# A change to a kernel

A Trainium2 kernel in raw Bass. Each change is traced through the code before it is run; then its result is given, and at the end why.

## The inputs

From the reference program:

~~~python
kernel_name = 'mk_xattn_ffn_d1_seqx_r2_2a6144'
~~~

The reference program's inputs, by name, type and shape:

~~~text
x: float32 [1, 4096, 512]
ctx_1024: float32 [1, 3202, 512]
L0_xattn_Wk: float32 [512, 512]
L0_xattn_Wv: float32 [512, 512]
L0_xattn_bv: float32 [512]
L0_xattn_Wq: float32 [512, 512]
L0_xattn_bq: float32 [512]
L0_xattn_Wo: float32 [512, 512]
L0_xattn_bo: float32 [512]
L0_ffn_w_router: float32 [512, 16]
L0_ffn_w_fc: float32 [16, 512, 256]
L0_ffn_w_gate: float32 [16, 512, 256]
L0_ffn_w_proj: float32 [16, 256, 512]
~~~

## The kernel

This version passes the check below. Parts that the changes do not touch are left out, as marked.

~~~python
from contextlib import ExitStack
import concourse.bass as bass
from concourse import mybir
ALU = mybir.AluOpType
ACT = mybir.ActivationFunctionType
AX_X = mybir.AxisListType.X
F32, F16, BF16, I32 = mybir.dt.float32, mybir.dt.float16, mybir.dt.bfloat16, mybir.dt.int32
P = 128
EPS = 1e-5
XN_S = 2.0 ** 10
W_S = 2.0 ** 10
CTX_S = 2.0 ** 7
Q_S = 2.0 ** 7
# ... lines 14 to 16 left out
def three_passes(pe, out, stationary, moving, first, last):
    s_hi, s_lo = stationary
    m_hi, m_lo = moving
    pe.matmul(out, s_hi, m_hi, start=first, stop=False)
    pe.matmul(out, s_hi, m_lo, start=False, stop=False)
    return pe.matmul(out, s_lo, m_hi, start=False, stop=last)
def build(nc, x, ctx_in, Wk, Wv, bv, Wq, bq, Wo, bo, w_router, w_fc, w_gate, w_proj, out):
    _, T, D = x.shape
    S = ctx_in.shape[1]
    E, _, H = w_fc.shape
    KT = D // P
    NT = T // P
    G4 = 4
    NG = NT // G4
    NK = S // P
    TAIL = S - NK * P
    CAP = 2 * T // E
# ... lines 34 to 36 left out
    ctx2 = ctx_in.rearrange("a s d -> (a s) d")
    out_t = out.rearrange("a (n p) d -> (a n) p d", p=P)
    q_dram = nc.dram_tensor("q_dram", [NT, KT, P, 2 * P], F16, kind="Internal").ap()
    x1_dram = nc.dram_tensor("x1_dram", [NT, P, D], F32, kind="Internal").ap()
    rows_dram = nc.dram_tensor("rows_dram", [T, 2 * D], F16, kind="Internal").ap()
    TW = 16
    tbl_dram = nc.dram_tensor("tbl_dram", [2 * E * CAP, TW], F32, kind="Internal").ap()
    eo_dram = nc.dram_tensor("eo_dram", [E * CAP, D], F32, kind="Internal").ap()
    with ExitStack() as whole:
        def sem(name):
            return whole.enter_context(nc.semaphore(name))
        def sb(name, shape, dt, ctx=whole):
            return ctx.enter_context(nc.sbuf_tensor(name, shape, dt))
        ident = sb("ident", [P, P], F32)
# ... lines 51 to 53 left out
        bo_row = sb("bo_row", [P, D], F32)
# ... lines 55 to 60 left out
        s_const = sem("s_const")
        with ExitStack() as attn:
# ... lines 63 to 69 stand in the diff
    return nc
def setup(nc, v):
    sb, sem = v["sb"], v["sem"]
    x_t, ctx2, q_dram, tbl_dram, TW = (v[n] for n in ("x_t", "ctx2", "q_dram", "tbl_dram", "TW"))
# ... lines 74 to 80 stand in the diff
        c_raw = sb("c_raw", [P, 3, D], F32, c)
        xnT = sb("xnT", [P, 2, KT, 2, G4 * P], F16, c)
# ... lines 83 to 105 stand in the diff
        s_x = [sem(f"s_x{i}") for i in range(G4)]
        s_c = [sem(f"s_c{i}") for i in range(3)]
        s_tail = sem("s_tail")
        s_zero = sem("s_zero")
# ... lines 110 to 116 left out
        xT_lo = sem("xT_lo")
# ... lines 118 to 123 stand in the diff
        qb_pe = sem("qb_pe")
        qb_ready = sem("qb_ready")
        q_f_ready = sem("q_f_ready")
# ... lines 127 to 129 left out
        wo_pe = sem("wo_pe")
        wo_sb = sem("wo_sb")
        bvb = sem("bvb")
        bo_pe = sem("bo_pe")
# ... lines 134 to 140 stand in the diff
            @block.sync
            def _(sp):
                def load_x(n, k):
# ... lines 144 to 153 stand in the diff
                    sp.wait_ge(q_hi, G4 * g + k + 1)
                    sp.wait_ge(q_lo, G4 * g + k + 1)
                    sp.dma_start(q_dram[bass.ds(g * G4, G4), k].rearrange("j p c -> p j c"),
# ... lines 157 to 159 left out
                    load_x(n, n % G4)
# ... lines 161 to 180 stand in the diff
                    sp.wait_ge(q_out[i], 16 * NG * 2)
            @block.gpsimd
            def _(pool):
                pool.memset(ident[:], 0.0).then_inc(s_const, 1)
                pool.memset(nhalf[:], -0.5).then_inc(s_const, 1)
                pool.memset(eps_c[:], EPS).then_inc(s_const, 1)
                pool.memset(ones[:], 1.0).then_inc(s_const, 1)
                pool.memset(zrow[:], 0.0).then_inc(s_zr, 1)
# ... lines 189 to 192 left out
                pool.tensor_copy(ident16[:], ident[:]).then_inc(s_const, 1)
# ... lines 194 to 198 left out
                def q_low(g, k):
                    pool.wait_ge(q_hi, G4 * g + k + 1)
                    pool.tensor_tensor(q_st[:, k % 2, :, 1, :], q_f[:, k % 2].rearrange("p (j c) -> p j c", c=P),
                                       q_st[:, k % 2, :, 0, :], ALU.subtract).then_inc(q_lo, 1)
                for n in range(2 * G4):
                    deviation(n)
                def step(g, more_x):
                    for k in range(G4):
                        if more_x:
                            deviation(G4 * (g + 2) + k)
                        q_low(g, k)
# ... lines 210 to 212 left out
                step(NG - 1, False)
            @block.scalar
            def _(act):
# ... lines 216 to 226 stand in the diff
                    act.activation(out, bank[4 + u % 2][:], ACT.Copy, scale=W_S).then_inc(mm_hi, 1)
                def xT_high(g, k, b):
                    act.wait_ge(xT_pe, G4 * g + k + 1)
# ... lines 230 to 283 stand in the diff
                def stats(n, k, s_load):
# ... lines 285 to 288 left out
                def normed(n, k):
                    dve.wait_ge(rstd_ready, n + 1)
                    dve.tensor_scalar(xs[:, k, :], x_raw[:, k, :], mv[:, 0:1], rstd[:],
                                      ALU.subtract, ALU.mult).then_inc(xs_ready, 1)
                def xT_low(g, k, b):
                    dve.wait_ge(xT_hi, G4 * g + k + 1)
                    dve.scalar_tensor_tensor(out=xnT[:, b, :, 1, k * P:(k + 1) * P],
# ... lines 296 to 307 stand in the diff
                                             op0=ALU.mult, op1=ALU.subtract).then_inc(c_lo, 1)
                def q_high(g, k):
                    wait_for(dve, q_out[k % 2], 16 * (2 * g + k // 2))
                    dve.wait_ge(q_f_ready, G4 * g + k + 1)
                    dve.tensor_copy(q_st[:, k % 2, :, 0, :],
                                    q_f[:, k % 2].rearrange("p (j c) -> p j c", c=P)).then_inc(q_hi, 1)
                def product_low(u, out, hi, n_hi):
                    dve.wait_ge(mm_hi, n_hi)
                    dve.scalar_tensor_tensor(out=out, in0=bank[4 + u % 2][:], scalar=W_S, in1=hi,
                                             op0=ALU.mult, op1=ALU.subtract).then_inc(mm_free, 1)
# ... lines 318 to 331 stand in the diff
                            stats(G4 * (g + 2) + k, k, 16 * (g + 3))
                        if more:
# ... lines 334 to 339 stand in the diff
                step(0, 0, True, True)
                with dve.Fori(1, NG - 3, 2) as g:
                    step(g, 1, True, True)
                    step(g + 1, 0, True, True)
                step(NG - 3, 1, True, True)
                step(NG - 2, 0, True, False)
                step(NG - 1, 1, False, False)
# ... lines 347 to 362 stand in the diff
                def xT(g, k):
                    pe.wait_ge(xs_ready, G4 * g + k + 1)
                    if not isinstance(g, int) or G4 * g + k >= 2:
                        pe.wait_ge(xT_lo, G4 * g + k - 1)
                    for t in range(KT):
                        last = pe.transpose(bank[k % 2][:, t * P:(t + 1) * P], xs[:, k, t * P:(t + 1) * P], ident[:])
# ... lines 369 to 375 stand in the diff
                def q_mm(g, k, b):
                    if k == 0:
                        pe.wait_ge(xT_lo, G4 * (g + 1))
                    if k >= 2 or not isinstance(g, int) or g > 0:
                        pe.wait_ge(q_f_ready, G4 * g + k - 1)
                    for t in range(KT):
                        last = three_passes(pe, bank[4 + k % 2][:],
# ... lines 383 to 459 stand in the diff
def attend(nc, v):
    sb, sem = v["sb"], v["sem"]
    x_t, q_dram, x1_dram, rows_dram, w_router = (v[n] for n in ("x_t", "q_dram", "x1_dram", "rows_dram", "w_router"))
# ... lines 463 to 469 stand in the diff
    width = [min(512, S - 512 * c) for c in range(NCH)]
    tiles = [min(4, NK - 4 * b) for b in range(NB)]
    SKIP = float(1 << 20)
    with ExitStack() as c_:
        def buf(name, shape, dt):
            return sb(name, shape, dt, c_)
        qt = buf("qt", [P, KT, 2 * P], F16)
        s_sb = buf("s_sb", [P, S], F32)
        p_sb = buf("p_sb", [P, S], F32)
        pT = buf("pT", [P, NK, 2, P], F16)
        mxc = buf("mxc", [P, NCH], F32)
# ... lines 481 to 492 stand in the diff
        xs2 = buf("xs2", [P, D], F32)
        row16 = buf("row16", [P, 2 * D], F16)
# ... lines 495 to 510 left out
        before = buf("before", [P, P], BF16)
# ... lines 512 to 524 left out
        acc = c_.enter_context(nc.psum_tensor("acc", [P, 512], F32))
        ps_t = c_.enter_context(nc.psum_tensor("ps_t", [P, 512], F32))
        ps_m = c_.enter_context(nc.psum_tensor("ps_m", [P, 512], F32))
# ... lines 528 to 535 left out
        t_pe = sem("t_pe")
# ... lines 537 to 547 stand in the diff
        x1_out = sem("x1_out")
# ... lines 549 to 555 left out
        xT_ev = sem("xT_ev")
# ... lines 557 to 560 left out
        idx_rdy = sem("idx_rdy")
# ... lines 562 to 565 left out
        with nc.Block() as block:
# ... lines 567 to 583 left out
                def step(t, post, more):
                    if more:
                        sp.wait_ge(sc_pe, NCH * (t + 2))
                        load_q(t + 2)
                    if post:
                        store_x1(t - 1)
                        store_rows(t - 1)
                    sp.wait_ge(xb_rdy, t + 1)
                    if more or post:
                        load_x(t + 1)
# ... lines 594 to 640 left out
                def step(t):
                    deviation(t - 1)
                    add_bias(t)
                    scatter(t - 1)
# ... lines 645 to 652 left out
            def _(act):
                def high(t, b):
                    n = tiles[b]
                    act.wait_ge(t_pe, NB * t + b + 1)
                    act.activation(pT[:, 4 * b:4 * b + n, 0, :], pt[b % 2][:, 0:n * P].rearrange("p (j c) -> p j c", c=P),
                                   ACT.Copy).then_inc(pt_hi, 1)
                def exponentials(t):
                    act.wait_ge(bias_rdy, t + 1)
                    if not isinstance(t, int) or t > 0:
                        act.wait_ge(t_pe, NB * t)
# ... lines 663 to 671 stand in the diff
                    act.activation(row16[:, 0:D], xs2[:], ACT.Copy, scale=XN_S).then_inc(xs_hi, 1)
                def xT_copy(t):
                    act.wait_ge(xT_pe2, t + 1)
                    act.activation(xT2[:], ps_t[:].rearrange("p (j c) -> p j c", c=P), ACT.Copy).then_inc(xT_ev, 1)
                def router_sum(t):
                    act.wait_ge(oh_rdy, t + 1)
                    act.activation(rex[:], lg[:], ACT.Exp, bias=negm[:],
# ... lines 679 to 696 stand in the diff
                step(0, False, True)
                step(1, True, True)
# ... lines 699 to 705 stand in the diff
                act.wait_ge(rx_done, NT)
            @block.vector
            def _(dve):
                def evacuate(t, c):
# ... lines 710 to 712 left out
                    dve.tensor_scalar(s_sb[:, 512 * c:512 * c + width[c]], sc[c % 3][:, 0:width[c]], 1.0, None,
                                      ALU.mult, ALU.max, accum_out=mxc[:, c:c + 1]).then_inc(sc_ev, 1)
                def bias(t):
# ... lines 716 to 718 left out
                    dve.tensor_scalar(negb[:], mx[:], -SM / (CTX_S * Q_S), PR_LN * LN2,
# ... lines 720 to 728 stand in the diff
                def low(t, b):
                    n = tiles[b]
                    dve.wait_ge(pt_hi, NB * t + b + 1)
                    if b == NB - 1:
# ... lines 733 to 751 stand in the diff
                    dve.drain()
                    dve.bn_aggr(mv[:], st6[:]).then_inc(mv_rdy, 1)
                def normed(t):
                    dve.wait_ge(rs_rdy, t + 1)
                    dve.tensor_scalar(xs2[:], x1[:], mv[:, 0:1], rstd[:], ALU.subtract, ALU.mult).then_inc(xs_rdy, 1)
                def rows_low(t):
                    dve.wait_ge(xs_hi, t + 1)
                    dve.scalar_tensor_tensor(out=row16[:, D:2 * D], in0=xs2[:], scalar=XN_S, in1=row16[:, 0:D],
                                             op0=ALU.mult, op1=ALU.subtract).then_inc(xs_lo, 1)
# ... lines 761 to 769 left out
                def route(t):
# ... lines 771 to 783 left out
                def place(t):
# ... lines 785 to 795 left out
                    dve.tensor_scalar(ic[:], ib[:], float(CAP), SKIP, ALU.is_ge, ALU.mult)
                    dve.tensor_tensor(ib[:], ib[:], sg[:], ALU.mult)
                    dve.drain()
# ... lines 799 to 830 stand in the diff
                bias(0)
                step(0, False, True)
                step(1, True, True)
# ... lines 834 to 841 stand in the diff
                route(NT - 1)
                place(NT - 1)
                dve.wait_ge(tot_pe, 1)
                dve.tensor_copy(tot1[:], ps_t[:, 0:E]).then_inc(tot_rdy, 1)
            @block.tensor
            def _(pe):
# ... lines 848 to 857 left out
                def transposed(t, b):
                    wait_for(pe, pt_lo, NB * t if b < 2 else NB * t + b - 1)
# ... lines 860 to 864 left out
                    if b == NB - 1:
                        pe.wait_ge(tail_rdy, t + 1)
                        last = pe.transpose(pt[b % 2][0:3 * TAIL, P:2 * P], tail3[:].rearrange("p a k -> p (a k)"), ident[:])
# ... lines 868 to 874 stand in the diff
                        three_passes(pe, acc[:], (pT[:, k, 0, :], pT[:, k, 1, :]), (vv[:, k, 0, :], vv[:, k, 1, :]),
# ... lines 876 to 894 stand in the diff
                        last = pe.transpose(ps_t[:, k * P:(k + 1) * P], xs2[:, k * P:(k + 1) * P], ident[:])
# ... lines 896 to 901 stand in the diff
                def places(t):
                    pe.wait_ge(oh_rdy, t + 1)
                    pe.matmul(ps_m[:, 0:2 * E], before[:], oh[:].rearrange("p k e -> p (k e)"), start=True, stop=False)
                    pe.matmul(ps_m[:, 0:2 * E], ones_b[:], acc_oh[:].rearrange("p k e -> p (k e)"),
                              start=False, stop=True).then_inc(pos_pe, 1)
# ... lines 907 to 929 stand in the diff
                for c in range(NCH):
                    scores(0, c)
                step(0, False, True)
                step(1, True, True)
# ... lines 934 to 941 stand in the diff
                pe.wait_ge(idx_rdy, NT)
                pe.matmul(ps_t[:, 0:E], ones_b[:], acc_oh[:, 0, :], start=True, stop=True).then_inc(tot_pe, 1)
def experts(nc, v):
    sb, sem = v["sb"], v["sem"]
    w_fc, w_gate, w_proj, out_t = (v[n] for n in ("w_fc", "w_gate", "w_proj", "out_t"))
    x1_dram, rows_dram, eo_dram = (v[n] for n in ("x1_dram", "rows_dram", "eo_dram"))
    tbl_dram, TW, T, ident = v["tbl_dram"], v["TW"], v["T"], v["ident"]
    D, KT, NT, E, CAP, H = (v[n] for n in ("D", "KT", "NT", "E", "CAP", "H"))
# ... lines 950 to 954 left out
    with ExitStack() as c_:
        def buf(name, shape, dt):
            return sb(name, shape, dt, c_)
# ... lines 958 to 972 left out
        xT = buf("xTe", [P, KT, 2, CAP], F16)
# ... lines 974 to 1013 left out
        with nc.Block() as block:
# ... lines 1015 to 1032 left out
                def step(e, before, more_gf, more_p):
                    if more_gf:
                        sp.wait_ge(wgl, 2 * (e + 2))
                        load_gf(e + 2)
                    if before:
                        for j in range(J):
                            store(e - 1, j)
                    if more_p:
                        sp.wait_ge(wpl, e + 1)
                        load_p(e + 1)
# ... lines 1043 to 1133 left out
            def _(dve):
# ... lines 1135 to 1211 left out
                with dve.Fori(0, NT // (PER * SETS)) as m:
                    for i in range(SETS):
# ... lines 1214 to 1217 left out
                        for q in range(2):
                            for j in range(PER):
                                y = x1s[:, bass.ds(PER * n + j, 1), :].rearrange("p a d -> p (a d)")
                                last = dve.scalar_tensor_tensor(out=y, in0=got[:, i, 2 * j + q, :],
# ... lines 1222 to 1262 left out
                def step(e, b, before, more):
                    for u in range(4):
                        up(e, u, b)
                    if more:
                        for j in range(J):
                            rows_T(e + 1, j)
                    if before:
                        for j in range(J):
                            down(e - 1, j, 1 - b)
# ... lines 1272 to 1305 left out
~~~

## The check

Each version is built for the chip and then run in the instruction-level simulator with its race detector on. The run must end, and the outputs must be finite and agree with the reference within bounds. A version can fail by a data race, a semaphore race, a deadlock, NaN or inf, wrong values, a read of memory that it has not written, or a refusal by the build. The simulator fills memory that was never written with NaN and refuses most reads of bytes that still belong to an earlier tile. The race detector takes semaphore waits and drains, with what follows from them, as order. Queue order serves between TensorE's matmuls and transposes, except in the row-tile case below; on another engine it does not order a compute instruction's write after an earlier compute instruction's read, whatever the distance. It also counts as data races, when nothing orders them, two engines on one PSUM bank and 32-partition quadrant, reads included; two matmuls from different row tiles of one tiling mode into one bank and quadrant; and two Pool instructions in which different Q7 cores both read or both write the same 16 partitions, the cores being counted from each operand's start partition. A wait on an engine's compute instruction covers its earlier compute instructions. Most reads of SBUF or PSUM bytes last written under another tensor's name are refused, padding included.

## Change 1, to the kernel above

~~~diff
--- before.py
+++ after.py
@@ -63,7 +63,6 @@
             kT = sb("kT", [P, KT, 2, S], F16, attn)
             vv = sb("vv", [P, NK, 2, D], F16, attn)
             v_tail = sb("v_tail", [3 * TAIL, D], F16, attn)
-            g_w = sb("g_w", [P, KT, 2, D], F16, attn)
             setup(nc, locals())
             attend(nc, locals())
         experts(nc, locals())
@@ -74,7 +73,7 @@
     Wk, Wv, bv, Wq, bq, Wo, bo = (v[n] for n in ("Wk", "Wv", "bv", "Wq", "bq", "Wo", "bo"))
     D, S, KT, NT, G4, NG, NK, TAIL, E, CAP = (v[n] for n in ("D", "S", "KT", "NT", "G4", "NG", "NK", "TAIL", "E", "CAP"))
     ident, ident16, nhalf, eps_c, bo_row, s_const = (v[n] for n in ("ident", "ident16", "nhalf", "eps_c", "bo_row", "s_const"))
-    kT, vv, v_tail, g_w = v["kT"], v["vv"], v["v_tail"], v["g_w"]
+    kT, vv, v_tail = v["kT"], v["vv"], v["v_tail"]
     with ExitStack() as c:
         x_raw = sb("x_raw", [P, G4, D], F32, c)
         xs = sb("xs", [P, G4, D], F32, c)
@@ -83,23 +82,26 @@
         q_f = sb("q_f", [P, 2, G4 * P], F32, c)
         q_st = sb("q_st", [P, 2, G4, 2, P], F16, c)
         m_w = sb("m_w", [P, KT, 2, D], F16, c)
+        g_w = sb("g_w", [P, KT, 2, D], F16, c)
         w_a = sb("w_a", [P, KT, D], F32, c)
         w_b = sb("w_b", [P, KT, D], F32, c)
+        w_c = sb("w_c", [P, KT, D], F32, c)
         woT = sb("woT", [P, KT, D], F32, c)
         bq_c = sb("bq_c", [P, KT], F32, c)
         bv_c = sb("bv_c", [P, KT], F32, c)
         bo_1 = sb("bo_1", [1, D], F32, c)
         ones = sb("ones", [P, P], F32, c)
-        bv_b = sb("bv_b", [P, KT, P], F32, c)
+        bv_b = q_f[:, 0, :].rearrange("p (k c) -> p k c", c=P)
         qb = sb("qb", [P, KT], F32, c)
         st6 = sb("st6", [P, 6], F32, c)
         mv = sb("mv", [P, 2], F32, c)
         var_e = sb("var_e", [P, 1], F32, c)
         rstd = sb("rstd", [P, 1], F32, c)
-        zrow = sb("zrow", [P, E * CAP * TW // P], F32, c)
-        tail_f = sb("tail_f", [3 * TAIL, D], F32, c)
-        tail_hi = sb("tail_hi", [3 * TAIL, D], F16, c)
-        tail_lo = sb("tail_lo", [3 * TAIL, D], F16, c)
+        ZW = E * CAP * TW // P // 4
+        zrow = sb("zrow", [P, ZW], F32, c)
+        tail_f = sb("tail_f", [TAIL, D], F32, c)
+        tail_hi = sb("tail_hi", [TAIL, D], F16, c)
+        tail_lo = sb("tail_lo", [TAIL, D], F16, c)
         bank = [c.enter_context(nc.psum_tensor(f"bank{i}", [P, 512], F32)) for i in range(8)]
         s_w = [sem(f"s_w{i}") for i in range(4)]
         s_b = sem("s_b")
@@ -118,6 +120,9 @@
         c_pe = sem("c_pe")
         c_hi = sem("c_hi")
         c_lo = sem("c_lo")
+        v_pe = sem("v_pe")
+        v_hi = sem("v_hi")
+        v_lo = sem("v_lo")
         mm_pe = sem("mm_pe")
         mm_hi = sem("mm_hi")
         mm_free = sem("mm_free")
@@ -134,7 +139,7 @@
         bo_done = sem("bo_done")
         tail_step = sem("tail_step")
         kt_pe = sem("kt_pe")
-        kt_hi = sem("kt_hi")
+        kt_hi, kt_lo = sem("kt_hi"), sem("kt_lo")
         s_vt = sem("s_vt")
         w_free = sem("w_free")
         with nc.Block() as block:
@@ -144,10 +149,13 @@
                     sp.dma_start(x_raw[:, k, :], x_t[n, :, :]).then_inc(s_x[k], 16)
                 def load_c(n, j):
                     sp.dma_start(c_raw[:, j, :], ctx2[bass.ds(n * P, P), :]).then_inc(s_c[j], 16)
-                sp.dma_start(w_a[:], Wq.rearrange("(k p) d -> p k d", p=P)).then_inc(s_w[0], 16)
-                sp.dma_start(w_b[:], Wk.rearrange("(k p) d -> p k d", p=P)).then_inc(s_w[1], 16)
+                sp.dma_start(w_b[:], Wo.rearrange("(k p) d -> p k d", p=P)).then_inc(s_w[0], 16)
+                sp.dma_start(w_a[:], Wv.rearrange("(k p) d -> p k d", p=P)).then_inc(s_w[1], 16)
                 for k in range(G4):
                     load_x(k, k)
+                sp.dma_start(w_c[:], Wk.rearrange("(k p) d -> p k d", p=P)).then_inc(s_w[2], 16)
+                sp.wait_ge(wo_pe, KT)
+                sp.dma_start(w_b[:], Wq.rearrange("(k p) d -> p k d", p=P)).then_inc(s_w[3], 16)
                 for j in range(3):
                     load_c(j, j)
                 def store_q(g, k):
@@ -161,20 +169,17 @@
                 def step(g, more_x, more_c):
                     for k in range(G4):
                         if more_c and k < 3:
-                            sp.wait_ge(c_lo, 3 * g + k + 1)
+                            sp.wait_ge(c_pe, 3 * g + k + 1)
                             load_c(3 * (g + 1) + k, k)
                         store_q(g, k)
                         if more_x:
                             sp.wait_ge(xs_ready, G4 * (g + 2) + k + 1)
                             load_x(G4 * (g + 3) + k, k)
-                sp.wait_ge(qb_pe, 1)
-                sp.dma_start(w_a[:], Wv.rearrange("(k p) d -> p k d", p=P)).then_inc(s_w[2], 16)
-                sp.dma_start(w_b[:], Wo.rearrange("(k p) d -> p k d", p=P)).then_inc(s_w[3], 16)
                 with sp.Fori(0, NG - 3) as g:
                     step(g, True, True)
                 step(NG - 3, False, True)
                 step(NG - 2, False, True)
-                sp.wait_ge(c_lo, 3 * (NG - 1) + 1)
+                sp.wait_ge(c_pe, 3 * (NG - 1) + 1)
                 load_c(NK - 1, 0)
                 step(NG - 1, False, False)
                 for i in range(2):
@@ -216,11 +221,11 @@
                 act.dma_start(bq_c[:], bq.rearrange("(k p) -> p k", p=P), allow_slow_non_contiguous=True).then_inc(s_b, 16)
                 act.dma_start(bv_c[:], bv.rearrange("(k p) -> p k", p=P), allow_slow_non_contiguous=True).then_inc(s_b, 16)
                 act.dma_start(bo_1[:], bo.rearrange("(a d) -> a d", a=1)).then_inc(s_b, 16)
-                for i in range(3):
-                    act.dma_start(tail_f[TAIL * i:TAIL * (i + 1), :], ctx2[NK * P:S, :]).then_inc(s_tail, 16)
+                act.dma_start(tail_f[:], ctx2[NK * P:S, :]).then_inc(s_tail, 16)
                 act.wait_ge(s_zr, 1)
-                for h in range(2):
-                    act.dma_start(tbl_dram[h * E * CAP:(h + 1) * E * CAP].rearrange("(p r) c -> p (r c)", p=P),
+                n_zero = P * ZW // TW
+                for h in range(8):
+                    act.dma_start(tbl_dram[h * n_zero:(h + 1) * n_zero].rearrange("(p r) c -> p (r c)", p=P),
                                   zrow[:]).then_inc(s_zero, 16)
                 def product_high(u, out):
                     act.wait_ge(mm_pe, u + 1)
@@ -230,54 +235,61 @@
                     act.activation(xnT[:, b, :, 0, k * P:(k + 1) * P],
                                    bank[k % 2][:].rearrange("p (t c) -> p t c", c=P), ACT.Copy,
                                    scale=XN_S).then_inc(xT_hi, 1)
-                def ctx_high(n, j, g1):
-                    act.wait_ge(s_c[j], 16 * g1)
-                    act.activation(vv[:, bass.ds(n, 1), 0, :].rearrange("p a d -> p (a d)"), c_raw[:, j, :],
-                                   ACT.Copy, scale=CTX_S).then_inc(c_hi, 1)
+                def values_high(n, j):
+                    act.wait_ge(v_pe, n + 1)
+                    act.activation(vv[:, bass.ds(n, 1), 0, :].rearrange("p a d -> p (a d)"), bank[6 + j % 2][:],
+                                   ACT.Copy, scale=1.0 / W_S).then_inc(v_hi, 1)
+                def ctx_high(n, j):
                     act.wait_ge(c_pe, n + 1)
                     act.activation(kT[:, :, 0, bass.ds(n * P, P)],
                                    bank[2 + j % 2][:].rearrange("p (t c) -> p t c", c=P),
                                    ACT.Copy, scale=CTX_S).then_inc(c_hi, 1)
                 def q_float(g, k):
-                    act.wait_ge(mm_pe, KT + G4 * g + k + 1)
+                    act.wait_ge(mm_pe, 2 * KT + G4 * g + k + 1)
                     if k >= 2 or not isinstance(g, int) or g > 0:
                         act.wait_ge(q_lo, G4 * g + k - 1)
                     act.activation(q_f[:, k % 2], bank[4 + k % 2][:], ACT.Identity, bias=qb[:, k:k + 1],
                                    scale=Q_S / (XN_S * W_S)).then_inc(q_f_ready, 1)
-                for k in range(G4):
+                for u in range(KT):
+                    act.wait_ge(wo_pe, u + 1)
+                    act.activation(woT[:, u, :], bank[2 + u % 2][:], ACT.Copy).then_inc(wo_sb, 1)
+                for k in range(2):
                     xT_high(0, k, 0)
                 for u in range(KT):
-                    product_high(u, m_w[:, u, 0, :])
+                    product_high(u, g_w[:, u, 0, :])
+                for k in range(2, G4):
+                    xT_high(0, k, 0)
+                act.wait_ge(bo_pe, 1)
+                act.activation(bo_row[:], bank[6][:], ACT.Copy).then_inc(bo_done, 1)
+                for u in range(KT):
+                    product_high(KT + u, m_w[:, u, 0, :])
                 act.wait_ge(qb_ready, 1)
                 def step(g, b, more):
                     for k in range(G4):
                         if more:
                             xT_high(g + 1, k, 1 - b)
                         if k < 3:
-                            ctx_high(3 * g + k, k, g + 1)
+                            ctx_high(3 * g + k, k)
+                        if k > 0:
+                            values_high(3 * g + k - 1, k - 1)
                         q_float(g, k)
                 step(0, 0, True)
                 with act.Fori(1, NG - 1, 2) as g:
                     step(g, 1, True)
                     step(g + 1, 0, True)
                 step(NG - 1, 1, False)
-                ctx_high(NK - 1, 0, NG + 1)
+                ctx_high(NK - 1, 0)
                 act.wait_ge(kt_pe, 1)
-                act.activation(kT[:, :, 0, NK * P:S], bank[7][:, 0:KT * TAIL].rearrange("p (t c) -> p t c", c=TAIL),
+                act.activation(kT[:, :, 0, NK * P:S], bank[3][:, 0:KT * TAIL].rearrange("p (t c) -> p t c", c=TAIL),
                                ACT.Copy, scale=CTX_S).then_inc(kt_hi, 1)
-                for u in range(KT):
-                    act.wait_ge(wo_pe, u + 1)
-                    act.activation(woT[:, u, :], bank[u % 2][:], ACT.Copy).then_inc(wo_sb, 1)
-                for u in range(KT):
-                    act.wait_ge(mm_pe, KT + NT + u + 1)
-                    act.activation(g_w[:, u, 0, :], bank[4 + u % 2][:], ACT.Copy, scale=W_S).then_inc(mm_hi, 1)
-                act.wait_ge(bo_pe, 1)
-                act.activation(bo_row[:], bank[6][:], ACT.Copy).then_inc(bo_done, 1)
+                values_high(NK - 1, 0)
+                act.wait_ge(v_pe, NK + 1)
+                act.activation(tail_hi[:], bank[7][0:TAIL, :], ACT.Copy, scale=1.0 / W_S).then_inc(tail_step, 1)
                 act.wait_ge(tail_step, 2)
-                act.dma_start(v_tail[0:2 * TAIL, :], tail_hi[0:2 * TAIL, :]).then_inc(s_vt, 16)
-                act.dma_start(v_tail[2 * TAIL:3 * TAIL, :], tail_lo[2 * TAIL:3 * TAIL, :]).then_inc(s_vt, 16)
-                act.wait_ge(s_vt, 32)
-                act.wait_ge(s_zero, 32)
+                for i, part in enumerate((tail_hi, tail_hi, tail_lo)):
+                    act.dma_start(v_tail[TAIL * i:TAIL * (i + 1), :], part[:]).then_inc(s_vt, 16)
+                act.wait_ge(s_vt, 48)
+                act.wait_ge(s_zero, 16 * 8)
                 act.wait_ge(bo_done, 1)
             @block.vector
             def _(dve):
@@ -296,12 +308,14 @@
                                              in0=bank[k % 2][:].rearrange("p (t c) -> p t c", c=P), scalar=XN_S,
                                              in1=xnT[:, b, :, 0, k * P:(k + 1) * P],
                                              op0=ALU.mult, op1=ALU.subtract).then_inc(xT_lo, 1)
+                def values_low(n, j):
+                    dve.wait_ge(v_hi, n + 1)
+                    dve.scalar_tensor_tensor(out=vv[:, bass.ds(n, 1), 1, :].rearrange("p a d -> p (a d)"),
+                                             in0=bank[6 + j % 2][:], scalar=1.0 / W_S,
+                                             in1=vv[:, bass.ds(n, 1), 0, :].rearrange("p a d -> p (a d)"),
+                                             op0=ALU.mult, op1=ALU.subtract).then_inc(v_lo, 1)
                 def ctx_low(n, j):
-                    dve.wait_ge(c_hi, 2 * n + 2)
-                    dve.scalar_tensor_tensor(out=vv[:, bass.ds(n, 1), 1, :].rearrange("p a d -> p (a d)"),
-                                             in0=c_raw[:, j, :], scalar=CTX_S,
-                                             in1=vv[:, bass.ds(n, 1), 0, :].rearrange("p a d -> p (a d)"),
-                                             op0=ALU.mult, op1=ALU.subtract)
+                    dve.wait_ge(c_hi, n + 1)
                     dve.scalar_tensor_tensor(out=kT[:, :, 1, bass.ds(n * P, P)],
                                              in0=bank[2 + j % 2][:].rearrange("p (t c) -> p t c", c=P), scalar=CTX_S,
                                              in1=kT[:, :, 0, bass.ds(n * P, P)],
@@ -318,14 +332,22 @@
                 for k in range(G4):
                     stats(k, k, 16)
                     normed(k, k)
+                dve.wait_ge(s_b, 48)
+                for k in range(KT):
+                    dve.tensor_scalar(bv_b[:, k, :], ones[:], bv_c[:, k:k + 1], None, ALU.mult).then_inc(bvb, 1)
+                for k in range(2):
+                    xT_low(0, k, 0)
+                for u in range(KT):
+                    product_low(u, g_w[:, u, 1, :], g_w[:, u, 0, :], u + 1)
+                for k in range(2, G4):
+                    xT_low(0, k, 0)
                 for k in range(G4):
-                    xT_low(0, k, 0)
                     stats(G4 + k, k, 32)
                     normed(G4 + k, k)
                 for u in range(KT):
-                    product_low(u, m_w[:, u, 1, :], m_w[:, u, 0, :], u + 1)
+                    product_low(u, m_w[:, u, 1, :], m_w[:, u, 0, :], KT + u + 1)
                 dve.wait_ge(qb_pe, 1)
-                dve.tensor_scalar(qb[:], bank[6][:, 0:KT], Q_S, None, ALU.mult).then_inc(qb_ready, 1)
+                dve.tensor_scalar(qb[:], bank[7][:, 0:KT], Q_S, None, ALU.mult).then_inc(qb_ready, 1)
                 def step(g, b, more, more_x):
                     for k in range(G4):
                         if more_x:
@@ -334,6 +356,8 @@
                             xT_low(g + 1, k, 1 - b)
                         if k < 3:
                             ctx_low(3 * g + k, k)
+                        if k > 0:
+                            values_low(3 * g + k - 1, k - 1)
                         if more_x:
                             normed(G4 * (g + 2) + k, k)
                         q_high(g, k)
@@ -347,16 +371,12 @@
                 ctx_low(NK - 1, 0)
                 dve.wait_ge(kt_hi, 1)
                 dve.scalar_tensor_tensor(out=kT[:, :, 1, NK * P:S],
-                                         in0=bank[7][:, 0:KT * TAIL].rearrange("p (t c) -> p t c", c=TAIL),
-                                         scalar=CTX_S, in1=kT[:, :, 0, NK * P:S], op0=ALU.mult, op1=ALU.subtract)
-                for k in range(KT):
-                    dve.tensor_scalar(bv_b[:, k, :], ones[:], bv_c[:, k:k + 1], None, ALU.mult).then_inc(bvb, 1)
-                for u in range(KT):
-                    product_low(u, g_w[:, u, 1, :], g_w[:, u, 0, :], KT + u + 1)
-                dve.wait_ge(s_tail, 48)
-                dve.tensor_scalar(tail_hi[:], tail_f[:], CTX_S, None, ALU.mult).then_inc(tail_step, 1)
+                                         in0=bank[3][:, 0:KT * TAIL].rearrange("p (t c) -> p t c", c=TAIL),
+                                         scalar=CTX_S, in1=kT[:, :, 0, NK * P:S],
+                                         op0=ALU.mult, op1=ALU.subtract).then_inc(kt_lo, 1)
+                values_low(NK - 1, 0)
                 dve.wait_ge(tail_step, 1)
-                dve.scalar_tensor_tensor(out=tail_lo[:], in0=tail_f[:], scalar=CTX_S, in1=tail_hi[:],
+                dve.scalar_tensor_tensor(out=tail_lo[:], in0=bank[7][0:TAIL, :], scalar=1.0 / W_S, in1=tail_hi[:],
                                          op0=ALU.mult, op1=ALU.subtract).then_inc(tail_step, 1)
             @block.tensor
             def _(pe):
@@ -369,7 +389,7 @@
                     last.then_inc(xT_pe, 1)
                 def cT(n, j, g1):
                     pe.wait_ge(s_c[j], 16 * g1)
-                    pe.wait_ge(c_lo, n if j == 0 else n - 1)
+                    wait_for(pe, c_lo, n if j == 0 else n - 1)
                     for t in range(KT):
                         last = pe.transpose(bank[2 + j % 2][:, t * P:(t + 1) * P], c_raw[:, j, t * P:(t + 1) * P], ident[:])
                     last.then_inc(c_pe, 1)
@@ -383,77 +403,77 @@
                                             (m_w[:, t, 0, k * P:(k + 1) * P], m_w[:, t, 1, k * P:(k + 1) * P]),
                                             (xnT[:, b, t, 0, :], xnT[:, b, t, 1, :]), t == 0, t == KT - 1)
                     last.then_inc(mm_pe, 1)
+                def times_g(out, n_rows, col):
+                    for t in range(KT):
+                        last = three_passes(pe, out, (kT[:, t, 0, bass.ds(col, n_rows)], kT[:, t, 1, bass.ds(col, n_rows)]),
+                                            (g_w[:, t, 0, :], g_w[:, t, 1, :]), t == 0, t == KT - 1)
+                    last.then_inc(v_pe, 1)
+                def values(n, j):
+                    pe.wait_ge(c_lo, n + 1)
+                    wait_for(pe, v_lo, n if j == 0 else n - 1)
+                    times_g(bank[6 + j % 2][:], P, n * P)
+                def weight_product(u, a, b, first):
+                    wait_for(pe, mm_free, first + u - 1)
+                    for t in range(KT):
+                        last = pe.matmul(bank[4 + u % 2][:], a[:, t, u * P:(u + 1) * P], b[:, t, :],
+                                         start=(t == 0), stop=(t == KT - 1))
+                    last.then_inc(mm_pe, 1)
                 pe.wait_ge(s_const, 5)
-                for k in range(G4):
-                    xT(0, k)
                 pe.wait_ge(s_w[0], 16)
-                pe.wait_ge(s_w[1], 16)
                 for u in range(KT):
                     if u >= 2:
-                        pe.wait_ge(mm_free, u - 1)
+                        pe.wait_ge(wo_sb, u - 1)
                     for t in range(KT):
-                        last = pe.matmul(bank[4 + u % 2][:], w_a[:, t, u * P:(u + 1) * P], w_b[:, t, :],
-                                         start=(t == 0), stop=(t == KT - 1))
-                    last.then_inc(mm_pe, 1)
+                        last = pe.transpose(bank[2 + u % 2][:, t * P:(t + 1) * P], w_b[:, t, u * P:(u + 1) * P], ident[:])
+                    last.then_inc(wo_pe, 1)
+                for k in range(2):
+                    xT(0, k)
+                pe.wait_ge(s_w[1], 16)
+                pe.wait_ge(wo_sb, KT)
+                for u in range(KT):
+                    weight_product(u, w_a, woT, 0)
+                for k in range(2, G4):
+                    xT(0, k)
                 pe.wait_ge(s_b, 48)
+                pe.wait_ge(bvb, KT)
+                for t in range(KT):
+                    pe.matmul(bank[6][:], bv_b[:, t, :], woT[:, t, :], start=(t == 0), stop=False)
+                pe.matmul(bank[6][:], ones[0:1, :], bo_1[:], start=False, stop=True).then_inc(bo_pe, 1)
+                pe.wait_ge(s_w[2], 16)
+                pe.wait_ge(s_w[3], 16)
+                for u in range(KT):
+                    weight_product(u, w_b, w_c, KT)
                 for u in range(KT):
                     for t in range(KT):
-                        last = pe.matmul(bank[6][:, u:u + 1], w_b[:, t, u * P:(u + 1) * P], bq_c[:, t:t + 1],
+                        last = pe.matmul(bank[7][:, u:u + 1], w_c[:, t, u * P:(u + 1) * P], bq_c[:, t:t + 1],
                                          start=(t == 0), stop=(t == KT - 1))
                 last.then_inc(qb_pe, 1)
-                pe.wait_ge(mm_free, KT)
+                pe.wait_ge(mm_free, 2 * KT)
+                pe.wait_ge(bo_done, 1)
+                pe.wait_ge(qb_ready, 1)
                 def step(g, b, more):
                     for k in range(G4):
                         if more:
                             xT(g + 1, k)
                         if k < 3:
                             cT(3 * g + k, k, g + 1)
+                        if k > 0:
+                            values(3 * g + k - 1, k - 1)
                         q_mm(g, k, b)
-                def first_step():
-                    for k in range(G4):
-                        xT(1, k)
-                        if k < 3:
-                            pe.wait_ge(s_c[k], 16)
-                            if k == 2:
-                                pe.wait_ge(c_lo, 1)
-                            for t in range(KT):
-                                last = pe.transpose(bank[2 + k % 2][:, t * P:(t + 1) * P],
-                                                    c_raw[:, k, t * P:(t + 1) * P], ident[:])
-                            last.then_inc(c_pe, 1)
-                        q_mm(0, k, 0)
-                first_step()
+                step(0, 0, True)
                 with pe.Fori(1, NG - 1, 2) as g:
                     step(g, 1, True)
                     step(g + 1, 0, True)
                 step(NG - 1, 1, False)
                 cT(NK - 1, 0, NG + 1)
-                pe.wait_ge(s_tail, 48)
+                pe.wait_ge(s_tail, 16)
                 for t in range(KT):
-                    last = pe.transpose(bank[7][:, t * TAIL:(t + 1) * TAIL], tail_f[0:TAIL, t * P:(t + 1) * P],
+                    last = pe.transpose(bank[3][:, t * TAIL:(t + 1) * TAIL], tail_f[:, t * P:(t + 1) * P],
                                         ident[0:TAIL, 0:TAIL])
                 last.then_inc(kt_pe, 1)
-                pe.wait_ge(s_w[2], 16)
-                pe.wait_ge(s_w[3], 16)
-                for u in range(KT):
-                    if u >= 2:
-                        pe.wait_ge(wo_sb, u - 1)
-                    for t in range(KT):
-                        last = pe.transpose(bank[u % 2][:, t * P:(t + 1) * P], w_b[:, t, u * P:(u + 1) * P], ident[:])
-                    last.then_inc(wo_pe, 1)
-                pe.wait_ge(wo_sb, KT)
-                for u in range(KT):
-                    if u >= 2:
-                        pe.wait_ge(mm_free, KT + u - 1)
-                    else:
-                        pe.wait_ge(q_f_ready, NT - 1 + u)
-                    for t in range(KT):
-                        last = pe.matmul(bank[4 + u % 2][:], w_a[:, t, u * P:(u + 1) * P], woT[:, t, :],
-                                         start=(t == 0), stop=(t == KT - 1))
-                    last.then_inc(mm_pe, 1)
-                pe.wait_ge(bvb, KT)
-                for t in range(KT):
-                    pe.matmul(bank[6][:], bv_b[:, t, :], woT[:, t, :], start=(t == 0), stop=False)
-                pe.matmul(bank[6][:], ones[0:1, :], bo_1[:], start=False, stop=True).then_inc(bo_pe, 1)
+                values(NK - 1, 0)
+                pe.wait_ge(kt_lo, 1)
+                times_g(bank[7][0:TAIL, :], TAIL, NK * P)
 def wait_for(engine, semaphore, n):
     if not isinstance(n, int) or n > 0:
         engine.wait_ge(semaphore, n)
@@ -463,7 +483,7 @@
     tbl_dram, TW = v["tbl_dram"], v["TW"]
     D, S, KT, NT, NK, TAIL, E, CAP, SM = (v[n] for n in ("D", "S", "KT", "NT", "NK", "TAIL", "E", "CAP", "SM"))
     ident, nhalf, eps_c, bo_row = (v[n] for n in ("ident", "nhalf", "eps_c", "bo_row"))
-    kT, vv, v_tail, g_w = v["kT"], v["vv"], v["v_tail"], v["g_w"]
+    kT, vv, v_tail = v["kT"], v["vv"], v["v_tail"]
     R12, PP, M12, SE, OH2, tot1 = (v[n] for n in ("R12", "PP", "M12", "SE", "OH2", "tot1"))
     NCH = -(-S // 512)
     NB = -(-NK // 4)
@@ -481,12 +501,11 @@
         mx = buf("mx", [P, 1], F32)
         negb = buf("negb", [P, 1], F32)
         rsum = buf("rsum", [P, 1], F32)
+        rs_v = buf("rs_v", [P, 1], F32)
         rinv = buf("rinv", [P, 1], F32)
         th16 = buf("th16", [P, TAIL], F16)
         tail3 = buf("tail3", [P, 3, TAIL], F32)
         tailT = buf("tailT", [3 * TAIL, P], F16)
-        o_n = buf("o_n", [P, D], F32)
-        oT = buf("oT", [P, KT, 2, P], F16)
         x_in = buf("x_in", [P, D], F32)
         xb = buf("xb", [P, D], F32)
         x1 = buf("x1", [P, D], F32)
@@ -537,11 +556,6 @@
         pt_hi = sem("pt_hi")
         pt_lo = sem("pt_lo")
         pv_pe = sem("pv_pe")
-        on_rdy = sem("on_rdy")
-        oT_pe = sem("oT_pe")
-        oT_hi = sem("oT_hi")
-        oT_lo = sem("oT_lo")
-        pj_pe = sem("pj_pe")
         x_ld = sem("x_ld")
         xb_rdy = sem("xb_rdy")
         x1_rdy = sem("x1_rdy")
@@ -663,9 +677,6 @@
                         act.wait_ge(tail_rdy, t)
                     act.activation(p_sb[:], s_sb[:], ACT.Exp, bias=negb[:], scale=SM / (CTX_S * Q_S),
                                    accum_out=rsum[:]).then_inc(exp_done, 1)
-                def oT_high(t):
-                    act.wait_ge(oT_pe, t + 1)
-                    act.activation(oT[:, :, 0, :], ps_t[:].rearrange("p (j c) -> p j c", c=P), ACT.Copy).then_inc(oT_hi, 1)
                 def rows_high(t):
                     act.wait_ge(xs_rdy, t + 1)
                     wait_for(act, r_out, 16 * t)
@@ -679,18 +690,14 @@
                                    accum_out=SE[:, bass.ds(t, 1)]).then_inc(rx_done, 1)
                 def step(t, post, more):
                     if post:
-                        oT_high(t - 1)
+                        rows_high(t - 1)
+                        xT_copy(t - 1)
                     for b in range(3):
                         high(t, b)
                     if post:
-                        rows_high(t - 1)
-                    high(t, 3)
-                    if post:
-                        xT_copy(t - 1)
-                    for b in range(4, NB):
+                        router_sum(t - 1)
+                    for b in range(3, NB):
                         high(t, b)
-                    if post:
-                        router_sum(t - 1)
                     if more:
                         exponentials(t + 1)
                 exponentials(0)
@@ -699,7 +706,6 @@
                 with act.Fori(2, NT - 1) as t:
                     step(t, True, True)
                 step(NT - 1, True, False)
-                oT_high(NT - 1)
                 rows_high(NT - 1)
                 xT_copy(NT - 1)
                 router_sum(NT - 1)
@@ -720,9 +726,10 @@
                                       ALU.mult, ALU.add).then_inc(bias_rdy, 1)
                 def tail(t):
                     dve.wait_ge(exp_done, t + 1)
-                    dve.reciprocal(rinv[:], rsum[:])
+                    dve.tensor_scalar(rs_v[:], rsum[:], CTX_S, None, ALU.mult)
                     dve.tensor_copy(th16[:], p_sb[:, NK * P:S])
                     dve.drain()
+                    dve.reciprocal(rinv[:], rs_v[:])
                     dve.tensor_copy(tail3[:, 0, :], th16[:])
                     dve.tensor_copy(tail3[:, 2, :], th16[:])
                     dve.tensor_tensor(tail3[:, 1, :], p_sb[:, NK * P:S], th16[:], ALU.subtract).then_inc(tail_rdy, 1)
@@ -733,19 +740,11 @@
                         dve.tensor_copy(tailT[:], pt[b % 2][0:3 * TAIL, P:2 * P])
                     dve.tensor_tensor(pT[:, 4 * b:4 * b + n, 1, :], pt[b % 2][:, 0:n * P].rearrange("p (j c) -> p j c", c=P),
                                       pT[:, 4 * b:4 * b + n, 0, :], ALU.subtract).then_inc(pt_lo, 1)
-                def divide(t):
+                def residual(t):
                     dve.wait_ge(pv_pe, t + 1)
-                    wait_for(dve, oT_pe, t)
-                    dve.tensor_scalar(o_n[:], acc[:], rinv[:], None, ALU.mult).then_inc(on_rdy, 1)
-                def oT_low(t):
-                    dve.wait_ge(oT_hi, t + 1)
-                    dve.tensor_tensor(oT[:, :, 1, :], ps_t[:].rearrange("p (j c) -> p j c", c=P), oT[:, :, 0, :],
-                                      ALU.subtract).then_inc(oT_lo, 1)
-                def residual(t):
-                    dve.wait_ge(pj_pe, t + 1)
                     dve.wait_ge(xb_rdy, t + 1)
                     wait_for(dve, x1_out, 16 * t)
-                    dve.scalar_tensor_tensor(out=x1[:], in0=ps_m[:], scalar=1.0 / (CTX_S * W_S), in1=xb[:],
+                    dve.scalar_tensor_tensor(out=x1[:], in0=acc[:], scalar=rinv[:], in1=xb[:],
                                              op0=ALU.mult, op1=ALU.add).then_inc(x1_rdy, 1)
                     dve.drain()
                     dve.bn_stats(st6[:], x1[:])
@@ -799,32 +798,29 @@
                     dve.tensor_tensor(ia[:], ia[:], ib[:], ALU.add).then_inc(idx_rdy, 1)
                 def step(t, post, more):
                     if post:
-                        divide(t - 1)
+                        residual(t - 1)
                     for c in range(NCH if more else 0):
                         evacuate(t + 1, c)
                         if c == 2 and post:
-                            oT_low(t - 1)
+                            normed(t - 1)
+                            rows_low(t - 1)
                     if more:
                         bias(t + 1)
                     elif post:
-                        oT_low(t - 1)
+                        normed(t - 1)
+                        rows_low(t - 1)
                     tail(t)
                     low(t, 0)
                     low(t, 1)
                     if post:
-                        residual(t - 1)
+                        route(t - 1)
                     low(t, 2)
-                    if post:
-                        normed(t - 1)
-                        rows_low(t - 1)
                     low(t, 3)
                     low(t, 4)
                     if post:
-                        route(t - 1)
+                        place(t - 1)
                     low(t, 5)
                     low(t, 6)
-                    if post:
-                        place(t - 1)
                 dve.wait_ge(a_const, 10)
                 for c in range(NCH):
                     evacuate(0, c)
@@ -834,8 +830,6 @@
                 with dve.Fori(2, NT - 1) as t:
                     step(t, True, True)
                 step(NT - 1, True, False)
-                divide(NT - 1)
-                oT_low(NT - 1)
                 residual(NT - 1)
                 normed(NT - 1)
                 rows_low(NT - 1)
@@ -868,7 +862,7 @@
                     last.then_inc(t_pe, 1)
                 def times_context(t, b):
                     if b == 0:
-                        wait_for(pe, on_rdy, t)
+                        wait_for(pe, x1_rdy, t)
                     pe.wait_ge(pt_lo, NB * t + b + 1)
                     for j in range(tiles[b]):
                         k = 4 * b + j
@@ -876,19 +870,6 @@
                                      k == 0, False)
                     if b == NB - 1:
                         pe.matmul(acc[:], tailT[:], v_tail[:], start=False, stop=True).then_inc(pv_pe, 1)
-                def oT_pe_(t):
-                    pe.wait_ge(on_rdy, t + 1)
-                    wait_for(pe, xT_ev, t)
-                    for k in range(KT):
-                        last = pe.transpose(ps_t[:, k * P:(k + 1) * P], o_n[:, k * P:(k + 1) * P], ident[:])
-                    last.then_inc(oT_pe, 1)
-                def project(t):
-                    pe.wait_ge(oT_lo, t + 1)
-                    wait_for(pe, idx_rdy, t)
-                    for k in range(KT):
-                        last = three_passes(pe, ps_m[:], (oT[:, k, 0, :], oT[:, k, 1, :]), (g_w[:, k, 0, :], g_w[:, k, 1, :]),
-                                            k == 0, k == KT - 1)
-                    last.then_inc(pj_pe, 1)
                 def xT_pe_(t):
                     pe.wait_ge(xs_rdy, t + 1)
                     for k in range(KT):
@@ -896,6 +877,7 @@
                     last.then_inc(xT_pe2, 1)
                 def logits(t):
                     pe.wait_ge(xT_ev, t + 1)
+                    wait_for(pe, idx_rdy, t)
                     for k in range(KT):
                         last = pe.matmul(ps_m[:, 0:E], xT2[:, k, :], w_r[:, k, :], start=(k == 0), stop=(k == KT - 1))
                     last.then_inc(lg_pe, 1)
@@ -907,23 +889,19 @@
                 def step(t, post, more):
                     for c in range(NCH if more else 0):
                         scores(t + 1, c)
-                        if c == 1 and post:
-                            oT_pe_(t - 1)
+                        if c == 4 and post:
+                            xT_pe_(t - 1)
                     if post and not more:
-                        oT_pe_(t - 1)
+                        xT_pe_(t - 1)
                     transposed(t, 0)
                     transposed(t, 1)
                     if post:
-                        project(t - 1)
+                        logits(t - 1)
                     for b in range(NB):
                         times_context(t, b)
                         if b + 2 < NB:
                             transposed(t, b + 2)
-                        if post and b == 2:
-                            xT_pe_(t - 1)
                         if post and b == 3:
-                            logits(t - 1)
-                        if post and b == 5:
                             places(t - 1)
                 pe.wait_ge(a_const, 10)
                 pe.wait_ge(a_wr, 16)
@@ -934,8 +912,6 @@
                 with pe.Fori(2, NT - 1) as t:
                     step(t, True, True)
                 step(NT - 1, True, False)
-                oT_pe_(NT - 1)
-                project(NT - 1)
                 xT_pe_(NT - 1)
                 logits(NT - 1)
                 places(NT - 1)
~~~

### Trace

1. Hunks in order.
- g_w moves from the attention scope to setup's; w_c, v_pe/v_hi/v_lo and kt_lo are added. bv_b becomes a view of q_f[:, 0]; zrow shrinks to a quarter; the tail buffers have TAIL rows.
- SP: new weight order, w_b loaded twice, c_raw freed by c_pe.
- ACT, DVE, PE in setup: Wo is transposed first (banks 2, 3). Then come the g_w product, bo_row (bank 6), the m_w product and qb (bank 7). Each step gains values() on banks 6, 7, and the tail key goes to bank 3.
- Attend: rs_v is added; divide, oT and project are removed with their five semaphores. residual reads acc, and the post-work moves earlier.

2. Sizes. `low(t, 6)` is the last block, so NB=7. ctx tiles are 3·NG+1=NK, and tailT sits at columns P:2P of the last pt block, so that block has fewer than two tiles. NG=8, NK=25, NT=32, T=4096 fit, with KT=4 and D=512.

3. Space in setup, in bytes.
- vv 51200, v_tail 1024, g_w 8192, x_raw and xs 16384, c_raw 6144, xnT 16384, q_f and q_st 8192.
- m_w 8192, w_a/w_b/w_c 24576, woT 8192, bo_1 2048, ones 512, zrow 1024, tails 4096, small ones about 224. These sum to 156384.
- kT is 51200+16·TAIL, giving 207584+16·TAIL. The printed outer constants add about 2824: 210408+16·TAIL.
- The Trainium skill's SBUF page gives about 208 KiB usable. About 2,400 bytes remain for 16·TAIL (at most 672) and the router tables, whose declarations are left out. Growth against the passing version is 8192−2048−3072=3072. The printed lines show no overflow, but this stays a risk.

4. Does zeroing still cover the table? ZW=8192·16/128/4=256 and n_zero=128·256/16=2048 rows. Eight pieces make 16384 = 2·E·CAP rows. Each has 16 rows per partition, 256 floats. `s_zero, 16 * 8` matches eight DMAs.

5. Is Wq written over Wo too soon? SP waits `wo_pe, KT`, after all four transposes. These need s_w[0], s_const and wo_sb, none of which depends on later SP work. w_a holds Wv, and G = Wv-block.T @ woT as before. m_w = w_b(Wq).T @ w_c(Wk) is the same product, and qb uses w_c(Wk).

6. Startup order. PE: wo, xT 0-1, products 0-3, xT 2-3, bo, products 4-7, qb. ACT: woT, xT_high 0-1, product_high 0-3, xT_high 2-3, bo_row, product_high 4-7. DVE: normed 0-3, bv_b, xT_low 0-1, product_low 0-3, xT_low 2-3, normed 4-7, product_low 4-7. xT(0,2) waits xT_lo≥1, met before product_low. The orders agree, so no cycle.
Product 4 on bank 4 waits mm_free≥3, which covers product 2; product 5 waits 4. mm_hi and mm_free both end at 8; q_float waits mm_pe from 9 on.

7. Is bv_b written before its inputs exist? `ones` comes from a Pool memset ahead of the deviation calls. normed waits rstd_ready; the increment's line is not printed, but deviation is the Pool work that feeds it, so the earlier memset is covered. bv_c is covered by `s_b, 48`. PE waits `bvb, KT`. ACT overwrites q_f[:, 0] only after `bo_pe, 1`. The bytes carry the one name q_f, so that suspicion is answered.

8. Does normed(4+k) overwrite xs[:, k] while PE reads? xT_low(0,k) waits xT_hi, hence xT_pe. All four precede the second stats loop. Consecutive stats/normed pairs have the same form as the first, unchanged loop.

9. Banks entering the steps. PE waits mm_free 8, bo_done and qb_ready, so banks 4-7 are empty; banks 2, 3 were covered by `wo_sb, KT`. cT: n=0 and 1 skip, n=2 (bank 2) waits c_lo 1, n=3 (bank 2) waits 3, n=4 (bank 3) waits 3. Each exceeds the need. values follows the same pattern with v_lo on 6 and 7. ACT hands each bank to DVE through v_hi, so the two never read it together.

10. Deadlock inside a step? At k, PE values(3g+k−1) needs c_lo 3g+k, given by DVE's ctx_low in iteration k−1. values_low comes before normed, but xT(g+1,k) needs normed only from step g−1. q_mm(g,2) needs q_f_ready 4g+1. No circle.
c_raw is now read only by PE, so `c_pe` frees it. Loads of slot 0 total 8+1=9, matching cT(24,0,9) at 144.

11. The tail. cT(24) waits c_lo 24, so bank 3's last tenant (n=22) is out. kt_hi, kt_lo and the final PE wait order both halves of kT. values(24) waits v_lo 24; bank 7's tenant was n=22. v_pe reaches 26=NK+1. tail_step goes ACT 1, DVE 2, then three DMAs make s_vt 48. v_tail rows hi, hi, lo pair with tail3's hi, lo, hi.

12. Scales. kT·g_w carries CTX_S·W_S and evacuation multiplies by 1/W_S, so vv carries CTX_S. rinv = 1/(rsum·CTX_S) removes it. The three-pass split keeps the precision style of before. DVE has at most one PSUM input in each new instruction.

13. rs_v: written, drain, then reciprocal. Its next write lies beyond residual's drain. rinv is read in residual(t) after pv_pe t+1, which follows tail_rdy, issued after the reciprocal. ACT's next rsum write waits tail_rdy, which covers the read.

14. Removed waits in attend.
- on_rdy guarded acc: now x1_rdy t, incremented by the only reader.
- xT_ev guarded ps_t: logits(t−2) already made PE wait xT_ev t−1 before xT_pe_(t−1).
- idx_rdy guarded ps_m: moved to logits.
- xs2 overwritten by normed(t−1): residual's pv_pe t covers xT_pe_(t−2), and rows_low(t−2) waited xs_hi.
- tail3 and tailT: covered by pv_pe.
- The lg reader router_sum(t−1) precedes exponentials(t+1), which DVE's tail(t+1) awaits before route(t). At the end, xs_hi NT covers it.

15. Deadlock in attend at middle t. scores(t+1,4) needs evacuate 1; normed follows evacuate 2, which needs scores 2. xT_pe_ then runs, xT_copy, high 0, low 0 and low 1, with logits ahead of route. places sits after times_context(t,3) and transposed(t,5), needing low 3; DVE reaches place after low 4. router_sum follows high 2, needing route after low 1. SP's store_x1(t−2) belongs to its step t−1. At t=31 without scores, residual, normed and xT_pe_ run directly. All counts advance.

16. Weighing. No certain fault appears. The riskiest new access is values' write of banks 6 and 7, closed by `wait_for(pe, v_lo, n if j == 0 else n - 1)`. The other risks are the SBUF total with its unprinted tables and the moved router work. The forecast is a pass.

Verdict before the run: it passes the check (chance of passing: 84 in 100).

### Result

The version passed the check.

## Why change 1 passed

A near version failed with a data race:

~~~text
RaceCondition: Single-core race (core 0)
READ(bv_c) without proper synchronization with prior op WRITE(bv_c) that updates s_b to 32, but this READ only waited on s_b >= 0. The prior op is SDMA packets on HWDGE queue of Activation (qActDynamicHW) engines 0,1,2,3,4,5,6,7,8,9,10,11,12,13,14,15 (#1 on engine 0).
Prior Instruction I-380 : ACT DMACopy out=[dt.float32@bv_c_set:[[4, 128], [1, 4], [1, 1]]] in=[dt.float32@in_L0_xattn_bv_dram_set:[[1, 128], [128, 4], [1, 1]]] queue=qActDynamicHW mode=Copy oob_is_err=True cce_op=AluOpType.bypass single_packet=False ant_dge_precooked=True  update:S[s_b]+=16
[cut]
~~~

From that version to this one:

~~~diff
--- before.py
+++ after.py
@@ -333,4 +333,5 @@
                     stats(k, k, 16)
                     normed(k, k)
+                dve.wait_ge(s_b, 48)
                 for k in range(KT):
                     dve.tensor_scalar(bv_b[:, k, :], ones[:], bv_c[:, k:k + 1], None, ALU.mult).then_inc(bvb, 1)
~~~

The bias broadcast `dve.tensor_scalar(bv_b[:, k, :], ones[:], bv_c[:, k:k + 1], ...)` was the easiest place to break. Before the change it ran late on DVE, after `dve.wait_ge(qb_pe, 1)`. PE had passed `pe.wait_ge(s_b, 48)` before the `qb_pe` increment, so DVE inherited the order against the bias loads. The change moves the broadcast ahead of that wait, where nothing DVE has waited on follows from `s_b`. This version therefore puts `dve.wait_ge(s_b, 48)` directly before the loop.

The near version differs by exactly that line. Its message names a READ of `bv_c` against the ACT DMA that brings `s_b` to 32, with the reader having waited only on `s_b >= 0`. PE's own `s_b` wait comes later and orders nothing for DVE.

The value counts too. Three ACT DMAs add 16 each to `s_b`, and `bv_c` is the second. The Trainium skill's DMA page says that DMAs in flight sharing a semaphore can fill each other's counts, so only the full 48 proves that `bv_c` has landed. A wait at 32 was not run. The message decides that an order is required; the code and that page explain the 48. The simulator's pass proves nothing about a chip.

The trace in hindsight. The forecast was right. Step 7 decided it: "bv_c is covered by `s_b, 48`", the very line whose absence raced. Step 9 is false in "Each exceeds the need": n=2 waits for 1 and needs 1 (bank 2's tenant was n=0), n=3 waits for 3 and needs 3 (tenant n=2); of the three listed only n=4 exceeds, waiting for 3 where 2 suffices (tenant n=1). The waits still suffice. Step 3 left the SBUF total open because the router tables are not printed; the pass shows that the build accepts it. Step 7 also leaned on the unprinted `rstd_ready` increment for `ones`, and the detector's pass supports that order.

To carry over. When a read of DMA-loaded data moves earlier on an engine, find the wait at its old place that covered the load, and check that the new place waits for, or inherits the order after, the full count of the DMAs that can be in flight together on that semaphore.
